# Second-stage prologue reordered: the first item starts before the slice-logit weights are scaled and the attention weights folded

A Trainium2 kernel in raw Bass, reviewed for correctness before it was run.

## The reference

~~~python
import numpy as np
import jax
import jax.numpy as jnp
def _softmax(x, axis=-1):
    return jax.nn.softmax(x, axis=axis)
def _gelu(x):
    return jax.nn.gelu(x, approximate=True)
def _silu(x):
    return jax.nn.silu(x)
def _sigmoid(x):
    return jax.nn.sigmoid(x)
def _layernorm(x, axis=-1, eps=1e-05):
    m = jnp.mean(x, axis=axis, keepdims=True)
    v = jnp.var(x, axis=axis, keepdims=True)
    return (x - m) / jnp.sqrt(v + eps)
def _scatter_add(tgt, idx, src, axis=0):
    return tgt.at[idx].add(src)
def _segment_sum(src, seg, n):
    return jax.ops.segment_sum(src, seg, n)
kernel_name = 'mk_gps_d1_gnn_r8_ab289f'
def setup_inputs(seed: int=0):
    np.random.seed(seed)
    _w = jnp.asarray
    def _rec_inputs():
        import jax
        import jax.numpy as jnp
        _gk = jax.random.key(seed)
        x = -0.0002117 + 1 * jax.random.normal(jax.random.fold_in(_gk, 1), (6250, 256), jnp.float32)
        src = jax.random.randint(jax.random.fold_in(_gk, 2), (100000,), 0, 6250, jnp.int32)
        dst = jnp.minimum((6250 * jax.random.uniform(jax.random.fold_in(_gk, 3), (100000,)) ** 2.0).astype(jnp.int32), 49999)
        _o = jnp.argsort(dst, stable=True)
        src = src[_o]
        dst = dst[_o]
        return (x, src, dst)
    x, src, dst = _rec_inputs()
    def _L0_gnn_setup():
        import jax, jax.numpy as jnp
        import numpy as np
        N_NODES = 12500
        N_EDGES = 400000
        D_IN = 256
        D_OUT = 256
        LEAKY_SLOPE = 0.01
        key = jax.random.key(seed)
        ks = jax.random.split(key, 8)
        s_in = 1.0 / np.sqrt(D_IN)
        s_out = 1.0 / np.sqrt(D_OUT)
        return {'features': jax.random.normal(ks[0], (N_NODES, D_IN), dtype=jnp.float32), 'indices': jax.random.randint(ks[1], (2, N_EDGES), 0, N_NODES, dtype=jnp.int64), 'W_layer': jax.random.uniform(ks[2], (D_OUT, D_IN), jnp.float32, -s_in, s_in), 'b_layer': jax.random.uniform(ks[3], (D_OUT,), jnp.float32, -s_in, s_in), 'w_a1': jax.random.uniform(ks[4], (1, D_OUT), jnp.float32, -s_out, s_out), 'b_a1': jax.random.uniform(ks[5], (1,), jnp.float32, -s_out, s_out), 'w_a2': jax.random.uniform(ks[6], (1, D_OUT), jnp.float32, -s_out, s_out), 'b_a2': jax.random.uniform(ks[7], (1,), jnp.float32, -s_out, s_out)}
    _L0_gnn_all = _L0_gnn_setup()
    _L0_gnn_in = {k: v for k, v in _L0_gnn_all.items() if k in ('W_layer', 'b_layer', 'w_a1', 'b_a1', 'w_a2', 'b_a2')}
    del _L0_gnn_all
    def _L0_mix_setup():
        import jax, jax.numpy as jnp
        import numpy as np
        D_MODEL = 256
        NUM_HEADS = 8
        DEPTH = D_MODEL // NUM_HEADS
        B, L = (32, 512)
        def _feature_map(x):
            return jax.nn.elu(x) + 1.0
        key = jax.random.key(seed)
        ks = jax.random.split(key, 9)
        sc = 1.0 / np.sqrt(D_MODEL)
        return {'x': jax.random.normal(ks[0], (B, L, D_MODEL), dtype=jnp.float32), 'wq': jax.random.normal(ks[1], (D_MODEL, D_MODEL), dtype=jnp.float32) * sc, 'bq': jnp.zeros((D_MODEL,), dtype=jnp.float32), 'wk': jax.random.normal(ks[2], (D_MODEL, D_MODEL), dtype=jnp.float32) * sc, 'bk': jnp.zeros((D_MODEL,), dtype=jnp.float32), 'wv': jax.random.normal(ks[3], (D_MODEL, D_MODEL), dtype=jnp.float32) * sc, 'bv': jnp.zeros((D_MODEL,), dtype=jnp.float32), 'wo': jax.random.normal(ks[4], (D_MODEL, D_MODEL), dtype=jnp.float32) * sc, 'bo': jnp.zeros((D_MODEL,), dtype=jnp.float32)}
    _L0_mix_all = _L0_mix_setup()
    _L0_mix_in = {k: v for k, v in _L0_mix_all.items() if k in ('wq', 'bq', 'wk', 'bk', 'wv', 'bv', 'wo', 'bo')}
    del _L0_mix_all
    def _L0_ffn_setup():
        import jax, jax.numpy as jnp
        import numpy as np
        DIM = 256
        H = 8
        D = 64
        G = 64
        INNER = H * D
        SCALE = D ** (-0.5)
        key = jax.random.key(seed)
        ks = jax.random.split(key, 12)
        B, N = (4, 2048)
        x = jax.random.normal(ks[0], (B, N, DIM), dtype=jnp.float32)
        s = lambda fan_in: 1.0 / np.sqrt(fan_in)
        W_fx = jax.random.normal(ks[1], (DIM, INNER), dtype=jnp.float32) * s(DIM)
        b_fx = jnp.zeros((INNER,), dtype=jnp.float32)
        W_x = jax.random.normal(ks[2], (DIM, INNER), dtype=jnp.float32) * s(DIM)
        b_x = jnp.zeros((INNER,), dtype=jnp.float32)
        A = jax.random.normal(ks[3], (G, D), dtype=jnp.float32)
        Q, _ = jnp.linalg.qr(A.T)
        W_slice = Q[:, :G].astype(jnp.float32)
        b_slice = jnp.zeros((G,), dtype=jnp.float32)
        W_q = jax.random.normal(ks[4], (D, D), dtype=jnp.float32) * s(D)
        W_k = jax.random.normal(ks[5], (D, D), dtype=jnp.float32) * s(D)
        W_v = jax.random.normal(ks[6], (D, D), dtype=jnp.float32) * s(D)
        W_out = jax.random.normal(ks[7], (INNER, DIM), dtype=jnp.float32) * s(INNER)
        b_out = jnp.zeros((DIM,), dtype=jnp.float32)
        temperature = jnp.ones((1, H, 1, 1), dtype=jnp.float32) * 0.5
        return {'x': x, 'W_fx': W_fx, 'b_fx': b_fx, 'W_x': W_x, 'b_x': b_x, 'W_slice': W_slice, 'b_slice': b_slice, 'W_q': W_q, 'W_k': W_k, 'W_v': W_v, 'W_out': W_out, 'b_out': b_out, 'temperature': temperature}
    _L0_ffn_all = _L0_ffn_setup()
    _L0_ffn_in = {k: v for k, v in _L0_ffn_all.items() if k in ('W_fx', 'b_fx', 'W_x', 'b_x', 'W_slice', 'b_slice', 'W_q', 'W_k', 'W_v', 'W_out', 'b_out', 'temperature')}
    del _L0_ffn_all
    return {'x': x, 'src': src, 'dst': dst, 'L0_gnn_W_layer': _L0_gnn_in['W_layer'], 'L0_gnn_b_layer': _L0_gnn_in['b_layer'], 'L0_gnn_w_a1': _L0_gnn_in['w_a1'], 'L0_gnn_b_a1': _L0_gnn_in['b_a1'], 'L0_gnn_w_a2': _L0_gnn_in['w_a2'], 'L0_gnn_b_a2': _L0_gnn_in['b_a2'], 'L0_mix_wq': _L0_mix_in['wq'], 'L0_mix_bq': _L0_mix_in['bq'], 'L0_mix_wk': _L0_mix_in['wk'], 'L0_mix_bk': _L0_mix_in['bk'], 'L0_mix_wv': _L0_mix_in['wv'], 'L0_mix_bv': _L0_mix_in['bv'], 'L0_mix_wo': _L0_mix_in['wo'], 'L0_mix_bo': _L0_mix_in['bo'], 'L0_ffn_W_fx': _L0_ffn_in['W_fx'], 'L0_ffn_b_fx': _L0_ffn_in['b_fx'], 'L0_ffn_W_x': _L0_ffn_in['W_x'], 'L0_ffn_b_x': _L0_ffn_in['b_x'], 'L0_ffn_W_slice': _L0_ffn_in['W_slice'], 'L0_ffn_b_slice': _L0_ffn_in['b_slice'], 'L0_ffn_W_q': _L0_ffn_in['W_q'], 'L0_ffn_W_k': _L0_ffn_in['W_k'], 'L0_ffn_W_v': _L0_ffn_in['W_v'], 'L0_ffn_W_out': _L0_ffn_in['W_out'], 'L0_ffn_b_out': _L0_ffn_in['b_out'], 'L0_ffn_temperature': _L0_ffn_in['temperature']}
def reference(x, src, dst, L0_gnn_W_layer, L0_gnn_b_layer, L0_gnn_w_a1, L0_gnn_b_a1, L0_gnn_w_a2, L0_gnn_b_a2, L0_mix_wq, L0_mix_bq, L0_mix_wk, L0_mix_bk, L0_mix_wv, L0_mix_bv, L0_mix_wo, L0_mix_bo, L0_ffn_W_fx, L0_ffn_b_fx, L0_ffn_W_x, L0_ffn_b_x, L0_ffn_W_slice, L0_ffn_b_slice, L0_ffn_W_q, L0_ffn_W_k, L0_ffn_W_v, L0_ffn_W_out, L0_ffn_b_out, L0_ffn_temperature):
    import jax
    import jax.numpy as jnp
    def _L0_gnn_ref(features, indices, W_layer, b_layer, w_a1, b_a1, w_a2, b_a2):
        import jax, jax.numpy as jnp
        import numpy as np
        N_NODES = 12500
        N_EDGES = 400000
        D_IN = 256
        D_OUT = 256
        LEAKY_SLOPE = 0.01
        n = features.shape[0]
        h = features @ W_layer.T + b_layer
        a1 = (h @ w_a1.T + b_a1)[:, 0]
        a2 = (h @ w_a2.T + b_a2)[:, 0]
        row = indices[0]
        col = indices[1]
        v = jax.nn.leaky_relu(a1[row] + a2[col], negative_slope=LEAKY_SLOPE)
        m = jax.ops.segment_max(v, row, num_segments=n)
        ev = jnp.exp(v - m[row])
        s = jax.ops.segment_sum(ev, row, num_segments=n)
        att = ev / s[row]
        out = jax.ops.segment_sum(att[:, None] * h[col], row, num_segments=n)
        return out
    def _L0_mix_ref(x, wq, bq, wk, bk, wv, bv, wo, bo):
        import jax, jax.numpy as jnp
        import numpy as np
        D_MODEL = 256
        NUM_HEADS = 8
        DEPTH = D_MODEL // NUM_HEADS
        B, L = (32, 512)
        def _feature_map(x):
            return jax.nn.elu(x) + 1.0
        b, l, _ = x.shape
        q = (x @ wq + bq).reshape(b, l, NUM_HEADS, DEPTH)
        k = (x @ wk + bk).reshape(b, l, NUM_HEADS, DEPTH)
        v = (x @ wv + bv).reshape(b, l, NUM_HEADS, DEPTH)
        q = _feature_map(q)
        k = _feature_map(k)
        kv = jnp.einsum('blhd,blhe->bhde', k, v)
        k_sum = jnp.sum(k, axis=1)
        qkv = jnp.einsum('blhd,bhde->blhe', q, kv)
        normalizer = jnp.einsum('blhd,bhd->blh', q, k_sum) + 1e-06
        out = qkv / normalizer[..., None]
        out = out.reshape(b, l, D_MODEL)
        return out @ wo + bo
    def _L0_ffn_ref(x, W_fx, b_fx, W_x, b_x, W_slice, b_slice, W_q, W_k, W_v, W_out, b_out, temperature):
        import jax, jax.numpy as jnp
        import numpy as np
        DIM = 256
        H = 8
        D = 64
        G = 64
        INNER = H * D
        SCALE = D ** (-0.5)
        B, N, _ = x.shape
        fx_mid = (x @ W_fx + b_fx).reshape(B, N, H, D).transpose(0, 2, 1, 3)
        x_mid = (x @ W_x + b_x).reshape(B, N, H, D).transpose(0, 2, 1, 3)
        temp = jnp.clip(temperature, 0.1, 5.0)
        slice_weights = jax.nn.softmax((x_mid @ W_slice + b_slice) / temp, axis=-1)
        slice_norm = slice_weights.sum(axis=2)
        slice_token = jnp.einsum('bhnc,bhng->bhgc', fx_mid, slice_weights)
        slice_token = slice_token / (slice_norm[..., None] + 1e-05)
        q = slice_token @ W_q
        k = slice_token @ W_k
        v = slice_token @ W_v
        attn = jax.nn.softmax(jnp.einsum('bhgc,bhkc->bhgk', q, k) * SCALE, axis=-1)
        out_slice = jnp.einsum('bhgk,bhkc->bhgc', attn, v)
        out_x = jnp.einsum('bhgc,bhng->bhnc', out_slice, slice_weights)
        out_x = out_x.transpose(0, 2, 1, 3).reshape(B, N, INNER)
        return out_x @ W_out + b_out
    edge_index = jnp.stack([src, dst])
    xn = _layernorm(x, axis=-1)
    x = x + _L0_gnn_ref(xn, edge_index, L0_gnn_W_layer, L0_gnn_b_layer, L0_gnn_w_a1, L0_gnn_b_a1, L0_gnn_w_a2, L0_gnn_b_a2) + _L0_mix_ref(xn[None], L0_mix_wq, L0_mix_bq, L0_mix_wk, L0_mix_bk, L0_mix_wv, L0_mix_bv, L0_mix_wo, L0_mix_bo)[0]
    x = x + _L0_ffn_ref(_layernorm(x, axis=-1)[None], L0_ffn_W_fx, L0_ffn_b_fx, L0_ffn_W_x, L0_ffn_b_x, L0_ffn_W_slice, L0_ffn_b_slice, L0_ffn_W_q, L0_ffn_W_k, L0_ffn_W_v, L0_ffn_W_out, L0_ffn_b_out, L0_ffn_temperature)[0]
    return x
_drawn_inputs = setup_inputs
def setup_inputs(seed=0):
    import zlib
    import numpy as np
    out = dict(_drawn_inputs(seed))
    spreads = {'L0_mix_bq': (0.0, 2.0),
     'L0_mix_bk': (0.0, 2.0),
     'L0_mix_bv': (0.0, 0.1),
     'L0_mix_bo': (0.0, 0.1),
     'L0_ffn_b_fx': (0.0, 0.1),
     'L0_ffn_b_x': (0.0, 0.8),
     'L0_ffn_b_slice': (0.0, 2.0),
     'L0_ffn_b_out': (0.0, 0.1),
     'L0_ffn_temperature': (0.5, 0.6)}
    factors = {'L0_gnn_w_a1': 3.868,
     'L0_mix_wq': 8.0,
     'L0_mix_wk': 5.018,
     'L0_mix_wv': 3.007,
     'L0_ffn_W_x': 8.0,
     'L0_ffn_W_slice': 8.0,
     'L0_ffn_W_q': 8.0,
     'L0_ffn_W_k': 8.0}
    for name, (base, spread) in spreads.items():
        noise = np.random.default_rng([zlib.crc32(name.encode()), seed]).standard_normal(out[name].shape)
        drawn = base * np.exp(spread * noise) if base else spread * noise
        out[name] = jnp.asarray(drawn.astype(out[name].dtype))
    for name, factor in factors.items():
        out[name] = (out[name] * factor).astype(out[name].dtype)
    return out
~~~

## The kernel before

This version passed the check below.

Parts that the change does not touch are left out, as marked.

~~~python
from contextlib import ExitStack
import concourse.bass as bass
from concourse import mybir
F32 = mybir.dt.float32
I32 = mybir.dt.int32
BF16 = mybir.dt.bfloat16
F16 = mybir.dt.float16
ALU = mybir.AluOpType
ACT = mybir.ActivationFunctionType
AX = mybir.AxisListType.X
N = 6250
D = 256
E = 100000
R = 125
RP = 126
T = N // R
DC = D // 128
JW = 784
JF = E // 128
BW = 56
NB = JW // BW
SB = 7
NS = JW // SB
SPB = BW // SB
HW = BW // 2
GPB = SPB // 2
GS = 8
GC = 1024 // 128
TW = D + 2
Q = 17
PQ = 2 * Q - 1
PAIR = PQ * 128 // GS
OWN_G, SHARED_G = (Q - 1) * 128 // GS, 128 // GS
REACH = OWN_G + SHARED_G
MOST_G = (E + NB * T * (GS - 1)) // GS
FULL = T // 2
ITEMS = 2 * (FULL + min(FULL, MOST_G // (REACH + 1)) + max(0, MOST_G - FULL * (REACH + 1)) // PAIR)
U = 3
LU = 2 * U
TAIL = T % LU or LU
ITEMS += (TAIL - ITEMS) % LU
DUMP = ITEMS // 2 * PAIR
OWN = 16384.0
SLOTS = 3
EMPTY_W, EMPTY_K = 671, 6
assert 128 * EMPTY_W * EMPTY_K == DUMP * 2 * GS
MIN_ROUNDS, MAX_ROUNDS = (T - TAIL) // LU, (ITEMS - TAIL) // LU
SURE = LU * (MIN_ROUNDS - 1)
assert BW * 128 // GS + T * (GS - 1) // GS + 1 <= 1024
assert DUMP + NB * 1024 < 65536
HEADS = 8
HD = D // HEADS
FH = 8
G = 64
INNER = FH * G
IC = INNER // 128
EPS = 1e-5
LN_EPS = 1e-5
NORM_EPS = 1e-6
SLICE_SCALE = G ** -0.5
# ... lines 61 to 78 left out
def bass_gps(nc, x, src, dst, gnn_W, gnn_b, gnn_wa1, gnn_ba1, gnn_wa2, gnn_ba2,
# ... lines 80 to 82 left out
    with ctx:
        def sem(name):
            return ctx.enter_context(nc.semaphore(name))
        def row(v):
            return v.rearrange("(a d) -> a d", a=1)
        psum = ctx.enter_context(nc.psum_tensor("psum", [128, 8 * 512], F32))
        bank = [psum[:, 512 * i:512 * (i + 1)] for i in range(8)]
        X = ctx.enter_context(nc.sbuf_tensor("X", [R, T, D], F32))
        BIG_W = T * INNER
        REST_W = 14800
        big = ctx.enter_context(nc.sbuf_tensor("big", [128, BIG_W], F32))
        rest = ctx.enter_context(nc.sbuf_tensor("rest", [128, REST_W], F32))
        table = nc.dram_tensor("node_table", [N, TW], F32, kind="Internal").ap()
        sw_store = nc.dram_tensor("slice_weights", [ITEMS + 2, 128, IC * RP], F32, kind="Internal").ap()
        xn_store = nc.dram_tensor("normalised_turned", [T, 128, DC * R], F32, kind="Internal").ap()
        groups = nc.dram_tensor("edge_groups", [DUMP + NB * 1024, 2 * GS], I32, kind="Internal").ap()
# ... lines 99 to 113 left out
        ROW_W = D + 3 + 2 * D
        BK_AT, BO_AT = D + 3, 2 * D + 3
        KEPT_AT = REST_W - DC * D - 2 * DC - (ROW_W + 1) // 2
        MIX_AT = KEPT_AT - DC * D - DC * HEADS - D
        mixing = Arena(rest, MIX_AT, KEPT_AT)
        M = mixing.take(128, DC, D)
# ... lines 120 to 124 left out
        with ExitStack() as _:
# ... lines 126 to 131 left out
            HALF_S = 64
# ... lines 133 to 207 left out
            WT = b.take(128, DC, D + 3)
            W_at = b.at
            ht = b.take(R, 2, TW + 1)
            W = Arena(big, W_at, b.at).take(128, DC, D)
# ... lines 212 to 215 left out
            TURNED_AT, STARTS_AT, ROW_STEPS, KSUM_AT = 256, 384, 10, 260
            UNITS = [[] for _ in range(NB)]
# ... lines 218 to 227 left out
            HOT_FREE = -(-b.at // (BW * T // 2))
            LATE = UNITS[9][0]
# ... lines 230 to 241 left out
            with nc.Block(no_gpsimd_drain=True) as block:
# ... lines 243 to 591 left out
                def _(dve):
# ... lines 593 to 628 left out
                    step(dve.tensor_scalar(srcf, srcf, 4.0, 4.0, ALU.mult, ALU.add))
                    dve.tensor_copy(low2, low.unsqueeze(2).to_broadcast([128, JW, 2])).then_inc(rk, 1)
                    n[0] += 1
                    step(dve.tensor_tensor(high2, srcf.unsqueeze(2).to_broadcast([128, JW, 2]),
# ... lines 633 to 659 left out
                    for to, rows in ((first2, slice(0, HALF_S)), (second2, slice(HALF_S, NS))):
                        n_rows = rows.stop - rows.start
                        dve.tensor_tensor(to[0:n_rows], off_i[rows], lo_i[rows], ALU.subtract).then_inc(offsets_made, 1)
                        dve.tensor_copy(to[HALF_S:HALF_S + n_rows], lo_i[rows]).then_inc(offsets_made, 1)
                    dve.wait_ge(summed, 2)
# ... lines 665 to 690 left out
                    dve.tensor_copy(jump[:, 0:1], goff[:, 0:1]).then_inc(table_part, 1)
                    dve.tensor_tensor(jump[:, 1:T], goff[:, 1:T], goff[:, 0:T - 1], ALU.subtract).then_inc(table_part, 1)
                    dve.tensor_tensor(jump[:, T:T + 1], blk_dump, goff[:, T - 1:T], ALU.subtract).then_inc(table_part, 1)
                    dve.wait_ge(table_part, 4)
                    dve.nop().then_inc(table_ready, 1)
# ... lines 696 to 704 left out
                    def split_places(k):
# ... lines 706 to 711 left out
                        dve.wait_ge(ints, 6 * k + 4)
                        dve.tensor_copy(part2, part_i.unsqueeze(2).to_broadcast([128, BW, 2])).then_inc(ints, 1)
                        dve.tensor_tensor(pos2, pos_a.unsqueeze(2).to_broadcast([128, BW, 2]),
                                          pos_b.unsqueeze(2).to_broadcast([128, BW, 2]), ALU.add).then_inc(ints, 1)
                        dve.wait_ge(ints, 6 * k + 6)
                    def spread(k, h):
# ... lines 718 to 888 left out
        with ExitStack() as _:
            b = Arena(big, 0, BIG_W)
            Gt = b.take(128, U, Q * TW)
            P = b.take(128, U, Q, R)
            O = b.take(128, U, Q, RP, dtype=BF16)
            own_T = b.take(R, Q * 128, dtype=BF16)
            yT = b.take(128, DC, R)
            L = b.take(R, INNER)
# ... lines 897 to 904 left out
            WL = a.take(128, DC, INNER)
# ... lines 906 to 913 left out
            V = a.take(128, R, Q)
# ... lines 915 to 930 left out
            AGG = a.take(R, D + 1)
            sinv, sinv_last = a.take(R, 1), a.take(R, 1)
            GROUPS = [range(g, min(g + 4, Q)) for g in range(0, Q, 4)]
            PARTS = [range(8), range(8, Q)]
            FRESH = [Q, Q - 1]
            TURNS = [range(g, min(g + 8, Q)) for g in range(0, Q, 8)]
            NG = len(TURNS)
# ... lines 938 to 949 left out
            NORM_AT, TURN_AT, MIXED_AT, Q_AT = 64, 128, 256, 260
# ... lines 951 to 963 left out
            SM, SZ, SA, SL = 7, 4, 4, 7
# ... lines 965 to 968 left out
            with nc.Block() as block:
                @block.sync
                def _(sp):
# ... lines 972 to 988 left out
                    with nc.allow_non_contiguous_dma(reason="columns of small vectors"):
                        sp.dma_start(Wx, W_x.rearrange("(c p) n -> p c n", p=128)).then_inc(fw_in, 16)
                        sp.dma_start(Wsl, W_slice).then_inc(fw_in, 16)
                        sp.dma_start(bx, b_x.rearrange("(h j) -> j h", h=FH)).then_inc(fw_in, 16)
                        sp.dma_start(bsl, row(b_slice).to_broadcast([128, G])).then_inc(fw_in, 16)
                        sp.dma_start(temp, temperature.rearrange("a h b c -> (a b c) h").to_broadcast([128, FH])
                                     ).then_inc(fw_in, 16)
# ... lines 996 to 998 left out
                    for to, of in attention_weights:
                        sp.dma_start(to, of).then_inc(aw_in, 16)
                    for i in range(SURE):
                        if i:
# ... lines 1003 to 1035 left out
                def _(pe):
                    more = pe.value_load(rounds, min_val=MIN_ROUNDS, max_val=MAX_ROUNDS)
                    pe.wait_ge(fw_in, 80)
                    for h in range(FH):
                        for c in range(DC):
                            i = h * DC + c
                            mm = pe.transpose(bank[i // 4][0:G, (i % 4) * 128:(i % 4 + 1) * 128],
                                              Wx[:, c, h * G:(h + 1) * G], ident)
                    mm.then_inc(fw_psum, 1)
                    pe.wait_ge(fw_done, 9)
                    for c in range(DC):
                        for h in range(FH):
                            pe.matmul(bank[4 + c][:, h * G:(h + 1) * G], WxT[:, h, c * 128:(c + 1) * 128], Wsl,
                                      start=True, stop=True)
                    for h in range(FH):
                        mm = pe.matmul(bank[6][:, h * G:(h + 1) * G], bx[:, h:h + 1].to_broadcast([G, 128]), Wsl,
                                       start=True, stop=True)
                    mm.then_inc(fw_psum, 1)
                    pe.wait_ge(aw_in, 112)
                    for i, w in enumerate((Wq, Wk, Wv)):
                        mm = pe.transpose(bank[7][0:G, i * G:(i + 1) * G], w, ident[0:G, 0:G])
                    mm.then_inc(fw_psum, 1)
                    pe.wait_ge(folded, 1)
                    pe.matmul(bank[7][0:G, 256:256 + G], turned_w[:, 0, :], turned_w[:, 1, :], start=True, stop=True
                              ).then_inc(fw_psum, 1)
                    for i in range(IC):
                        if i == IC - 1:
                            pe.wait_ge(folded, 2)
                        pe.matmul(bank[(0, 1, 2, 7)[i]][0:G, :], turned_w[:, 2, :],
                                  Wo[:, 2 * i:2 * i + 2, :].rearrange("c h d -> c (h d)"), start=True, stop=True
                                  ).then_inc(fw_psum, 1)
                    pe.wait_ge(fw_done, 19)
                    pe.wait_ge(folded, 2 + IC)
                    for b in range(2):
                        pe.matmul(bank[bSum + b][:, :], zero_row[:, 0:128], zero_row, start=True, stop=False,
                                  skip_group_check=True)
                    pe.matmul(bank[bAgg][0:R, 0:D + 1], zero_row[:, 0:R], zero_row[:, 0:D + 1], start=True,
                              stop=True).then_inc(used[U - 1], 1)
                    bank16 = [bank[i][0:R].bitcast(BF16) for i in bT]
                    pe.wait_ge(s_set, 3)
                    def turn(i, u):
                        pe.wait_ge(s_rows, i + 1)
                        for g, qs in enumerate(TURNS):
                            pe.wait_ge(s_turned, NG * i + g + 1)
                            for j, q in enumerate(qs):
                                mm = pe.transpose(bank16[g][:, j * 128:(j + 1) * 128], O[:, u, q, 0:R], ident16)
                            mm.then_inc(v_turned, 1)
                    def turn_largest(i):
                        pe.wait_ge(s_most, i + 1)
                        pe.transpose(bank[bMost][0:R, 0:128], most, ident).then_inc(s_mostT, 1)
                    def spread(i):
                        pe.wait_ge(s_turned, NG * i + 2 * NG)
                        pe.wait_ge(s_parts, 4 * i + 4)
                        pe.wait_ge(s_cme, i)
                        for q in range(Q):
                            mm = pe.matmul(bank[bMost][:, 128 + 6 * q:128 + 6 * q + 6], own_T[:, q * 128:(q + 1) * 128],
                                           parts.rearrange("p s w -> p (s w)"), start=True, stop=True)
                        mm.then_inc(s_cm, 1)
                    def sum_edges(i, u, odd, of):
                        for qs in of:
# ... lines 1096 to 1102 left out
                            if qs[-1] == Q - 1:
                                mm.then_inc(used[u], 1)
                    def turn_y(n, u, to=bF, freed=0):
                        pe.wait_ge(y_done, n + 1)
                        pe.wait_ge(swT_done, n - freed)
# ... lines 1108 to 1110 left out
                        mm.then_inc(yT_psum, 1)
                    def logits(n, to=bF, yT=yT):
                        pe.wait_ge(yT_done, n + 1)
                        pe.matmul(bank[to][0:R, :], ones3[:, 0:R], bias3, start=True, stop=False)
                        for c in range(DC):
                            mm = pe.matmul(bank[to][0:R, :], yT[:, c, :], WL[:, c, :], start=False, stop=c == DC - 1)
                        mm.then_inc(l_psum, 1)
                    def turn_weights(n, to=bF, L=L):
                        pe.wait_ge(sw_done, n + 1)
                        for c in range(IC):
                            mm = pe.matmul(bank[to][:, c * RP:(c + 1) * RP], L[:, c * 128:(c + 1) * 128], ident_one,
                                           start=True, stop=True)
                        mm.then_inc(swT_psum, 1)
                    def tokens(n, u, L=L, last=False):
                        for c in range(DC):
                            mm = pe.matmul(bank[bSum + c][:, :], y[:, u, c * 128:(c + 1) * 128], L, start=False, stop=last,
# ... lines 1127 to 1152 left out
                    def mix(m):
# ... lines 1154 to 1159 left out
                        mm.then_inc(mix_psum, 1)
                    def step(i, j, k, ahead, final=False):
                        u, n, odd = j % U, 2 * k + j // U, j % 2
                        v, w, nv = (u + 1) % U, (u + 2) % U, n + 1 if u == U - 1 else n
# ... lines 1164 to 1168 left out
                        sum_edges(i, u, odd, GROUPS[:3])
                        turn_inverse(i + 1)
                        turn_weights(i)
                        sum_edges(i, u, odd, GROUPS[3:])
                        spread_inverse(i + 1)
                        if ahead:
                            turn_largest(i + 1)
                        if final:
                            mix(i + 1)
                            turn_y(i + 1, v, bF2, 1)
                            logits(i + 1, bF2, yT2)
                            tokens(i, u)
                            return
                        tokens(i, u)
                        if ahead:
                            queries(i + 2, w, nv)
                        mix(i + 1)
                        turn_y(i + 1, v)
                    queries(1, 1, 0)
                    turn_y(0, 0)
                    pe.matmul(bank[bMix][0:R, MIXED_AT:MIXED_AT + D], zero_row[:, 0:R], zero_row[:, 0:D], start=True,
                              stop=True).then_inc(mix_psum, 1)
                    turn(0, 0)
                    turn_largest(0)
                    for i in range(SURE):
                        step(i, i % LU, i // LU, True)
                    with pe.Fori(MIN_ROUNDS - 1, more) as k:
                        for j in range(LU):
                            step(LU * k + j, j, k, True)
                    for j in range(TAIL):
                        step(LU * more + j, j, more, j < TAIL - 1, j == TAIL - 1)
                    last = LU * more + TAIL
                    turn_y(last + 1, (TAIL + 1) % U, bF, 1)
                    logits(last + 1)
                    turn_weights(last, bF2, L2)
                    tokens(last, TAIL % U, L2)
                    turn_weights(last + 1)
                    tokens(last + 1, (TAIL + 1) % U, L, True)
                    pe.wait_ge(sum_psum, last + 2)
                @block.scalar
                def _(act):
                    act.preload_act_table_set("natural_log_exp_and_others")
# ... lines 1211 to 1218 left out
                    def scores(i, u, part):
# ... lines 1220 to 1222 left out
                        for q in PARTS[part]:
                            act.activation(V[:, :, q], O[:, u, q, 0:R], ACT.Copy, scale=score[:, u, q:q + 1]).then_inc(s_v, 1)
                    def turned_y(n, of=bF, yT=yT, freed=0):
                        act.wait_ge(yT_psum, n + 1)
                        act.wait_ge(l_psum, n - freed)
                        act.copy(yT.rearrange("p c r -> p (c r)"), bank[of][:, 0:DC * R]).then_inc(yT_done, 1)
                    def soft_exp(n, L=L):
                        act.wait_ge(l_sub, n + 1)
# ... lines 1231 to 1234 left out
                    def turned_inverse(m):
                        act.wait_ge(normT_psum, m)
                        act.copy(normT, bank[bMix][0:HEADS, TURN_AT:TURN_AT + R]).then_inc(normT_done, 1)
                    def keep_weights(n, of=bF, swT=swT, freed=0):
                        act.wait_ge(swT_psum, n + 1)
                        act.wait_ge(sw_out, 16 * (n - freed))
                        act.wait_ge(norm_done, n - freed)
                        act.copy(swT.rearrange("p c r -> p (c r)"), bank[of][:, 0:IC * RP]).then_inc(swT_done, 1)
                        act.wait_ge(swT_done, n + 1)
                        act.dma_start(sw_store[bass.ds(n, 1)].rearrange("c p f -> (c p) f"),
# ... lines 1245 to 1250 left out
                    def normalise(i, u):
# ... lines 1252 to 1254 left out
                        act.activation(y[:, u], X[:, tile, :], ACT.Identity, bias=shift2, scale=scale2).then_inc(y_done, 1)
                    def step(i, u, ahead, final=False):
                        act.wait_ge(s_small, SM * i + SM)
                        act.activation(fade, mo, ACT.Exp).then_inc(s_fade, 1)
                        turned_y(i)
                        query_exp(i + 1)
                        act.wait_ge(s_z, SZ * i + SZ)
                        act.activation(weight, z, ACT.Exp).then_inc(s_exp, 1)
                        if ahead:
                            scores(i + 1, (u + 1) % U, 0)
                        soft_exp(i)
                        if ahead:
                            turned(i + 1)
                            scores(i + 1, (u + 1) % U, 1)
                        turned_inverse(i + 1)
                        if final:
                            root(i)
                            normalise(i, (u + 1) % U)
                            keep_weights(i)
                            return
                        keep_weights(i)
                        root(i)
                        normalise(i, (u + 1) % U)
                    act.wait_ge(fw_psum, 3)
                    act.copy(turned_w.rearrange("c i n -> c (i n)"), bank[7][0:G, 0:3 * G]).then_inc(folded, 1)
                    act.wait_ge(fw_psum, 4)
                    act.copy(Wqk, bank[7][0:G, 256:256 + G]).then_inc(folded, 1)
                    for i in range(IC):
                        act.wait_ge(fw_psum, 5 + i)
                        act.copy(Wvo[:, 2 * i:2 * i + 2, :].rearrange("c h d -> c (h d)"), bank[(0, 1, 2, 7)[i]][0:G, :]
                                 ).then_inc(folded, 1)
                    turned(0)
                    for part in range(2):
                        scores(0, 0, part)
                    for i in range(SURE):
                        step(i, i % U, True)
                    with act.Fori(MIN_ROUNDS - 1, more) as k:
                        for j in range(LU):
                            step(LU * k + j, j % U, True)
                    for j in range(TAIL):
                        step(LU * more + j, j % U, j < TAIL - 1, j == TAIL - 1)
                    last = LU * more + TAIL
                    turned_y(last, bF2, yT2, 1)
                    root(last)
                    soft_exp(last, L2)
                    normalise(last, (TAIL + 1) % U)
                    turned_y(last + 1)
                    keep_weights(last, bF2, swT2)
                    soft_exp(last + 1)
                    keep_weights(last + 1, freed=1)
                @block.vector
                def _(dve):
                    more = dve.value_load(rounds, min_val=MIN_ROUNDS, max_val=MAX_ROUNDS)
                    dve.memset(keepf, 0.0).then_inc(used[0], 1)
                    dve.memset(sinv, 0.0).then_inc(used[1], 1)
                    dve.memset(tops, 0.0).then_inc(half_used[0], 1)
                    dve.memset(zs, 0.0).then_inc(half_used[1], 1)
                    dve.memset(most, 0.0).then_inc(s_score, 3 * (U - 1))
                    dve.memset(top, 0.0).then_inc(half_used[2], 1)
                    dve.memset(norm_inv, 0.0).then_inc(q_psum, U)
                    dve.memset(zero_row, 0.0).then_inc(fw_done, 1)
                    dve.memset(slice_norm, 0.0).then_inc(s_set, 1)
                    dve.memset(cm_e, 0.0).then_inc(s_set, 1)
                    dve.memset(norm, 0.0).then_inc(qn_done, U)
                    dve.memset(y[:, 0], 0.0).then_inc(y_done, 1)
                    dve.memset(bias3, 0.0).then_inc(fw_done, 1)
                    dve.memset(ones3, 1.0).then_inc(fw_done, 1)
                    dve.memset(ident_one[:, R:RP], 1.0).then_inc(fw_done, 1)
                    dve.tensor_copy(ident_one[:, 0:R], ident[0:R, 0:R]).then_inc(fw_done, 1)
                    dve.memset(AGG, 0.0).then_inc(s_fin, 1)
                    dve.tensor_copy(ident16, ident).then_inc(s_set, 1)
                    dve.memset(left, 0.0).then_inc(s_turned, NG)
                    dve.tensor_copy(row_id_made, iota_r[:, 1:RP + 1]).then_inc(s_fin, 1)
# ... lines 1328 to 1330 left out
                    dve.wait_ge(s_base, 2)
                    dve.tensor_tensor(base_left, base, base_parts[:, :, 0], ALU.subtract).then_inc(s_base, 1)
                    dve.wait_ge(s_base, 3)
                    dve.tensor_copy(base_parts[:, :, 1], base_left).then_inc(s_base, 1)
                    dve.wait_ge(s_base, 4)
                    dve.tensor_tensor(base_parts[:, :, 2], base_left, base_parts[:, :, 1], ALU.subtract).then_inc(s_base, 1)
                    dve.wait_ge(s_base, 5)
                    dve.wait_ge(s_fin, 2)
                    dve.wait_ge(fw_in, 80)
                    dve.tensor_scalar(temp, temp, 0.1, 5.0, ALU.max, ALU.min).then_inc(s_temp, 1)
                    dve.wait_ge(s_temp, 1)
                    dve.reciprocal(temp, temp).then_inc(s_temp, 1)
                    dve.wait_ge(s_temp, 2)
                    dve.wait_ge(fw_psum, 1)
                    fw = [5]
                    def prepare(ins):
                        fw[0] += 1
                        ins.then_inc(fw_done, 1)
                        dve.wait_ge(fw_done, fw[0])
                    for i in range(4):
                        fw[0] += 1
                        dve.tensor_copy(WxT[:, 2 * i:2 * i + 2, :].rearrange("p h d -> p (h d)"), bank[i][0:G, :]
                                        ).then_inc(fw_done, 1)
                    dve.wait_ge(fw_psum, 2)
                    dve.tensor_copy(row_id_words, row_id_made.bitcast(F32)).then_inc(s_base, 1)
                    dve.wait_ge(s_base, 6)
                    def heads(p):
                        return temp[0:p].unsqueeze(2).to_broadcast([p, FH, G])
                    def split(ap):
                        return ap.rearrange("p (h g) -> p h g", h=FH)
                    for c in range(DC):
                        prepare(dve.tensor_tensor(split(WL[:, c, :]), split(bank[4 + c][:, :]), heads(128), ALU.mult))
                    prepare(dve.tensor_tensor(split(bL), split(bank[6][0:R, :]),
                                              bsl[0:R].unsqueeze(1).to_broadcast([R, FH, G]), ALU.add))
                    prepare(dve.tensor_tensor(split(bL), split(bL), heads(R), ALU.mult))
                    prepare(dve.tensor_copy(bL_part, bL))
                    dve.tensor_copy(bias3[0:1], bL[0:1]).then_inc(fw_done, 1)
                    fw[0] += 1
                    prepare(dve.tensor_tensor(bL_left, bL, bL_part, ALU.subtract))
                    prepare(dve.tensor_copy(bL_part, bL_left))
                    dve.tensor_copy(bias3[32:33], bL_left[32:33]).then_inc(fw_done, 1)
                    fw[0] += 1
                    prepare(dve.tensor_tensor(bias3[64:65], bL_left[64:65], bL_part[64:65], ALU.subtract))
                    assert fw[0] == 19
                    def add_sums(i, done, count):
                        dve.wait_ge(done, count)
                        dve.scalar_tensor_tensor(AGG, AGG, keepf, bank[bAgg][0:R, 0:D + 1], ALU.mult,
                                                 ALU.add).then_inc(s_agg, 1)
                        dve.wait_ge(s_agg, SA * i + 1)
                        dve.tensor_scalar(sinv, AGG[:, D:D + 1], 1e-30, None, ALU.max).then_inc(s_agg, 1)
                        dve.wait_ge(s_agg, SA * i + 2)
                        dve.reciprocal(sinv, sinv).then_inc(s_agg, 1)
                        dve.wait_ge(s_agg, SA * i + 3)
                        dve.tensor_tensor(sinv_last, sinv, is_last[0:R, bass.ds(i, 1)], ALU.mult).then_inc(s_agg, 1)
                    def tile_of(i):
                        return dve.value_load(item_tile[0:1, bass.ds(i, 1)], min_val=0, max_val=T - 1)
                    def inverse_norms(m, ahead):
                        dve.wait_ge(norm_psum, m)
                        if ahead:
                            dve.wait_ge(s_turned, NG * m + 2 * NG)
                        dve.tensor_scalar(norm, bank[bMix][0:R, NORM_AT:NORM_AT + HEADS], NORM_EPS, None, ALU.add
                                          ).then_inc(norm_eps, 1)
# ... lines 1393 to 1410 left out
                    def mix_in(i, tile):
# ... lines 1412 to 1414 left out
                        dve.scalar_tensor_tensor(X[:, tile, :], bank[bMix][0:R, MIXED_AT:MIXED_AT + D],
                                                 is_last[0:R, bass.ds(i, 1)], X[:, tile, :], ALU.mult,
                                                 ALU.add).then_inc(mixed, 1)
                    def add_x(i, tile, final=False):
                        dve.wait_ge(mixed, i + 1)
                        dve.wait_ge(s_agg, SA * i + SA)
# ... lines 1421 to 1442 left out
                    def finish_norm(i):
# ... lines 1444 to 1451 left out
                        dve.scalar_tensor_tensor(shift2, mv[:, 0:1], -1.0, scale2, ALU.mult, ALU.mult).then_inc(ln_step, 1)
                    def soft_below(n, of=bF, L=L, freed=0):
                        dve.wait_ge(l_psum, n + 1)
                        dve.tensor_reduce(top, split(bank[of][0:R, :]), AX, ALU.max).then_inc(l_top, 1)
                        dve.wait_ge(l_top, n + 1)
                        dve.wait_ge(sum_psum, n - freed)
                        dve.tensor_tensor(split(L), split(bank[of][0:R, :]), top.unsqueeze(2).to_broadcast([R, FH, G]),
                                          ALU.subtract).then_inc(l_sub, 1)
                    def soft_total(n, L=L):
                        dve.wait_ge(l_exp, n + 1)
                        dve.tensor_reduce(tot, split(L), AX, ALU.add).then_inc(l_tot, 1)
                    def soft_inverse(n):
                        dve.wait_ge(l_tot, n + 1)
# ... lines 1465 to 1474 left out
                    def mark_rows(i, j, k):
# ... lines 1476 to 1479 left out
                        if odd:
                            dve.tensor_scalar(local[:, Q - 1:Q], codes[:, Q - 1:Q].to_broadcast([128, 1, 2]),
                                              shared_half[:, bass.ds(U * k + j // 2, 1)], None, ALU.subtract).then_inc(s_base, 1)
                        dve.tensor_scalar(local[:, 0:FRESH[odd]], codes[:, 0:FRESH[odd]].to_broadcast([128, FRESH[odd], 2]),
                                          second_half[:, bass.ds(i, 1)], None, ALU.subtract).then_inc(s_local, 1)
                        if odd:
                            dve.wait_ge(s_base, 7 + U * k + j // 2)
# ... lines 1487 to 1492 left out
                    def scores(j, k, part):
# ... lines 1494 to 1500 left out
                        if part and odd:
                            dve.tensor_scalar(score[:, u, hi:Q], before[:, hi:Q, D + 1], a2min, None,
                                              ALU.subtract).then_inc(s_score, 1)
                        dve.tensor_scalar(score[:, u, lo:hi], rows[:, lo:hi, D + 1], a2min, None,
                                          ALU.subtract).then_inc(s_score, 2 if part and not odd else 1)
                    def largest(i):
                        dve.wait_ge(s_v, Q * i + Q)
                        dve.wait_ge(s_mostT, i)
                        dve.tensor_reduce(most, V, AX, ALU.max).then_inc(s_most, 1)
                    def maxima(i):
# ... lines 1511 to 1522 left out
                        small(5, dve.scalar_tensor_tensor(ls, zs, 0.01, zs, ALU.mult, ALU.max))
                        dve.tensor_tensor(mo, ls[:, 1:2], ls[:, 0:1], ALU.subtract).then_inc(s_small, 1)
                        dve.tensor_copy(parts[:, 0, 1:2], ls[:, 0:1]).then_inc(s_parts, 1)
                        dve.wait_ge(s_parts, 4 * i + 2)
                        small(7, dve.tensor_tensor(left, ls[:, 0:1], parts[:, 0, 1:2], ALU.subtract))
                        dve.tensor_copy(parts[:, 1, 1:2], left).then_inc(s_parts, 1)
                        dve.wait_ge(s_parts, 4 * i + 3)
                        dve.tensor_tensor(parts[:, 2, 1:2], left, parts[:, 1, 1:2], ALU.subtract).then_inc(s_parts, 1)
                        return tile
                    def exponents(i, u):
# ... lines 1533 to 1539 left out
                        dve.wait_ge(s_z, SZ * i + 2)
                        dve.tensor_tensor(z, z, cm_e[:, :, 1], ALU.subtract).then_inc(s_z, 1)
                        dve.wait_ge(s_z, SZ * i + 3)
                        dve.tensor_scalar(z, z, 0.0, None, ALU.min).then_inc(s_z, 1)
                    def weigh(i, u):
                        dve.wait_ge(s_exp, i + 1)
                        for q in range(Q):
                            dve.tensor_scalar(P[:, u, q, :], O[:, u, q, 0:R], weight[:, q:q + 1], None,
                                              ALU.mult).then_inc(s_w, 1)
                    def step(i, j, k, ahead, tile=None, final=False):
                        u, n = j % U, 2 * k + j // U
                        v, nv = (u + 1) % U, n + 1 if u == U - 1 else n
# ... lines 1552 to 1564 left out
                        weigh(i, u)
                        inverse_norms(i + 1, ahead)
                        if ahead:
                            scores(following_j, following_k, 1)
                        add_x(i, tile)
                        if ahead:
                            largest(i + 1)
                        if final:
                            finish_norm(i)
                            scale_q(i + 1)
                            add_norm(i)
                            return following
                        add_norm(i)
                        finish_norm(i)
                        scale_q(i + 1)
                        return following
                    mark_rows(0, 0, 0)
                    scores(0, 0, 0)
                    scores(0, 0, 1)
                    largest(0)
                    tile = None
                    for i in range(SURE):
                        tile = step(i, i % LU, i // LU, True, tile)
                    with dve.Fori(MIN_ROUNDS - 1, more) as k:
                        tile = None
                        for j in range(LU):
                            tile = step(LU * k + j, j, k, True, tile)
                    tile = None
                    for j in range(TAIL):
                        tile = step(LU * more + j, j, more, j < TAIL - 1, tile, j == TAIL - 1)
                    last = LU * more + TAIL
                    add_sums(last, used[(TAIL - 1) % U], 2 * more + (TAIL - 1) // U + 2)
                    mix_in(last, tile)
                    add_x(last, tile, True)
                    soft_below(last, bF2, L2, 1)
                    finish_norm(last)
                    soft_total(last, L2)
                    soft_inverse(last)
# ... lines 1603 to 1611 left out
        SW_GROUP = 10
        SW = big[:, 0:T * IC * RP].rearrange("p (t c r) -> p t c r", t=T, c=IC)
        sw_in = [sem(f"sw_in{i}") for i in range(T // SW_GROUP)]
        bSum = 5
        with ExitStack() as _:
# ... lines 1617 to 1620 left out
            Z = a.take(G, FH, D)
# ... lines 1622 to 1625 left out
            OB = 5
# ... lines 1627 to 1630 left out
            with nc.Block() as block:
# ... lines 1632 to 1641 left out
                def _(pe):
# ... lines 1643 to 1660 left out
                    pe.matmul(bank[3][0:G, 0:half], Wqk, sT[:, 0:half], start=True, stop=True)
                    pe.matmul(bank[4][0:G, 0:half], Wqk, sT[:, half:], start=True, stop=True).then_inc(ap, 1)
                    pe.wait_ge(ad, 6)
                    pe.wait_ge(ae, 3)
# ... lines 1665 to 1700 left out
                def _(act):
                    act.copy(tokT[:, 1, :], bank[bSum + 1][:, :]).then_inc(ae, 1)
                    act.wait_ge(ap, 2)
                    act.copy(den_row, bank[0][0:G, :]).then_inc(ae, 1)
                    act.wait_ge(ap, 4)
                    act.copy(sA[:, half:], bank[4][0:G, 0:half]).then_inc(ae, 1)
                    act.wait_ge(ad, 8)
                    act.activation(P, P, ACT.Exp, scale=SLICE_SCALE).then_inc(ae, 1)
                    for i in range(IC):
                        act.wait_ge(ap, (6 + i if i < 2 else 7 + i))
                        act.copy(Z[:, 2 * i:2 * i + 2, :].rearrange("k h d -> k (h d)"), bank[4 + i][0:G, :]).then_inc(ae, 1)
                    act.wait_ge(ad, 12)
                    for i in range(2, IC):
# ... lines 1714 to 1721 left out
                def _(dve):
                    n = [0]
                    def step(ins):
                        n[0] += 1
                        ins.then_inc(ad, 1)
                        dve.wait_ge(ad, n[0])
                    def split(ap_):
                        return ap_.rearrange("p (h g) -> p h g", h=FH)
                    step(dve.tensor_scalar(den, slice_norm, EPS, None, ALU.add))
# ... lines 1731 to 1765 left out
_INS = ["x", "src", "dst", "L0_gnn_W_layer", "L0_gnn_b_layer", "L0_gnn_w_a1", "L0_gnn_b_a1", "L0_gnn_w_a2",
# ... lines 1767 to 1769 left out
def kernel(**inputs):
# ... lines 1771 to 1776 left out
    for name in _INS:
        a = _np.ascontiguousarray(inputs[name])
        arrays[f"in_{name}_dram"] = a
        args.append(nc.dram_tensor(f"in_{name}_dram", a.shape, _mybir.dt.from_np(a.dtype), kind="ExternalInput").ap())
    result = nc.dram_tensor("out_dram", (N, D), F32, kind="ExternalOutput").ap()
# ... lines 1782 to 1785 left out
~~~

## The change

The change shortens the start of the item loop. The first item's one-hot rows, their turn and its first half of scores now run before the slice-logit weights and bias are scaled and before the attention weights are folded. The fold moves into `fold_weights()`, uses only `bank[bF]`, and is evacuated by VectorE instead of ScalarE. ScalarE can therefore go straight to `turned(0)` and the first item's scores while TensorE and VectorE finish the weights.

~~~diff
--- before.py
+++ after.py
@@ -1050,28 +1050,8 @@
                     for h in range(FH):
                         mm = pe.matmul(bank[6][:, h * G:(h + 1) * G], bx[:, h:h + 1].to_broadcast([G, 128]), Wsl,
                                        start=True, stop=True)
                     mm.then_inc(fw_psum, 1)
-                    pe.wait_ge(aw_in, 112)
-                    for i, w in enumerate((Wq, Wk, Wv)):
-                        mm = pe.transpose(bank[7][0:G, i * G:(i + 1) * G], w, ident[0:G, 0:G])
-                    mm.then_inc(fw_psum, 1)
-                    pe.wait_ge(folded, 1)
-                    pe.matmul(bank[7][0:G, 256:256 + G], turned_w[:, 0, :], turned_w[:, 1, :], start=True, stop=True
-                              ).then_inc(fw_psum, 1)
-                    for i in range(IC):
-                        if i == IC - 1:
-                            pe.wait_ge(folded, 2)
-                        pe.matmul(bank[(0, 1, 2, 7)[i]][0:G, :], turned_w[:, 2, :],
-                                  Wo[:, 2 * i:2 * i + 2, :].rearrange("c h d -> c (h d)"), start=True, stop=True
-                                  ).then_inc(fw_psum, 1)
-                    pe.wait_ge(fw_done, 19)
-                    pe.wait_ge(folded, 2 + IC)
-                    for b in range(2):
-                        pe.matmul(bank[bSum + b][:, :], zero_row[:, 0:128], zero_row, start=True, stop=False,
-                                  skip_group_check=True)
-                    pe.matmul(bank[bAgg][0:R, 0:D + 1], zero_row[:, 0:R], zero_row[:, 0:D + 1], start=True,
-                              stop=True).then_inc(used[U - 1], 1)
                     bank16 = [bank[i][0:R].bitcast(BF16) for i in bT]
                     pe.wait_ge(s_set, 3)
                     def turn(i, u):
                         pe.wait_ge(s_rows, i + 1)
@@ -1183,14 +1163,35 @@
                         if ahead:
                             queries(i + 2, w, nv)
                         mix(i + 1)
                         turn_y(i + 1, v)
+                    def fold_weights():
+                        pe.wait_ge(aw_in, 112)
+                        for i, w in enumerate((Wq, Wk, Wv)):
+                            mm = pe.transpose(bank[bF][0:G, i * G:(i + 1) * G], w, ident[0:G, 0:G])
+                        mm.then_inc(fw_psum, 1)
+                        pe.wait_ge(folded, 1)
+                        pe.matmul(bank[bF][0:G, 256:256 + G], turned_w[:, 0, :], turned_w[:, 1, :], start=True, stop=True
+                                  ).then_inc(fw_psum, 1)
+                        for i in range(IC):
+                            pe.wait_ge(folded, 2 + i)
+                            pe.matmul(bank[bF][0:G, :], turned_w[:, 2, :],
+                                      Wo[:, 2 * i:2 * i + 2, :].rearrange("c h d -> c (h d)"), start=True, stop=True
+                                      ).then_inc(fw_psum, 1)
+                        pe.wait_ge(folded, 2 + IC)
+                    turn(0, 0)
+                    pe.wait_ge(fw_done, 19)
+                    for b in range(2):
+                        pe.matmul(bank[bSum + b][:, :], zero_row[:, 0:128], zero_row, start=True, stop=False,
+                                  skip_group_check=True)
+                    pe.matmul(bank[bAgg][0:R, 0:D + 1], zero_row[:, 0:R], zero_row[:, 0:D + 1], start=True,
+                              stop=True).then_inc(used[U - 1], 1)
                     queries(1, 1, 0)
+                    fold_weights()
+                    turn_largest(0)
                     turn_y(0, 0)
                     pe.matmul(bank[bMix][0:R, MIXED_AT:MIXED_AT + D], zero_row[:, 0:R], zero_row[:, 0:D], start=True,
                               stop=True).then_inc(mix_psum, 1)
-                    turn(0, 0)
-                    turn_largest(0)
                     for i in range(SURE):
                         step(i, i % LU, i // LU, True)
                     with pe.Fori(MIN_ROUNDS - 1, more) as k:
                         for j in range(LU):
@@ -1274,16 +1275,8 @@
                             return
                         keep_weights(i)
                         root(i)
                         normalise(i, (u + 1) % U)
-                    act.wait_ge(fw_psum, 3)
-                    act.copy(turned_w.rearrange("c i n -> c (i n)"), bank[7][0:G, 0:3 * G]).then_inc(folded, 1)
-                    act.wait_ge(fw_psum, 4)
-                    act.copy(Wqk, bank[7][0:G, 256:256 + G]).then_inc(folded, 1)
-                    for i in range(IC):
-                        act.wait_ge(fw_psum, 5 + i)
-                        act.copy(Wvo[:, 2 * i:2 * i + 2, :].rearrange("c h d -> c (h d)"), bank[(0, 1, 2, 7)[i]][0:G, :]
-                                 ).then_inc(folded, 1)
                     turned(0)
                     for part in range(2):
                         scores(0, 0, part)
                     for i in range(SURE):
@@ -1350,29 +1343,10 @@
                     for i in range(4):
                         fw[0] += 1
                         dve.tensor_copy(WxT[:, 2 * i:2 * i + 2, :].rearrange("p h d -> p (h d)"), bank[i][0:G, :]
                                         ).then_inc(fw_done, 1)
-                    dve.wait_ge(fw_psum, 2)
                     dve.tensor_copy(row_id_words, row_id_made.bitcast(F32)).then_inc(s_base, 1)
                     dve.wait_ge(s_base, 6)
-                    def heads(p):
-                        return temp[0:p].unsqueeze(2).to_broadcast([p, FH, G])
-                    def split(ap):
-                        return ap.rearrange("p (h g) -> p h g", h=FH)
-                    for c in range(DC):
-                        prepare(dve.tensor_tensor(split(WL[:, c, :]), split(bank[4 + c][:, :]), heads(128), ALU.mult))
-                    prepare(dve.tensor_tensor(split(bL), split(bank[6][0:R, :]),
-                                              bsl[0:R].unsqueeze(1).to_broadcast([R, FH, G]), ALU.add))
-                    prepare(dve.tensor_tensor(split(bL), split(bL), heads(R), ALU.mult))
-                    prepare(dve.tensor_copy(bL_part, bL))
-                    dve.tensor_copy(bias3[0:1], bL[0:1]).then_inc(fw_done, 1)
-                    fw[0] += 1
-                    prepare(dve.tensor_tensor(bL_left, bL, bL_part, ALU.subtract))
-                    prepare(dve.tensor_copy(bL_part, bL_left))
-                    dve.tensor_copy(bias3[32:33], bL_left[32:33]).then_inc(fw_done, 1)
-                    fw[0] += 1
-                    prepare(dve.tensor_tensor(bias3[64:65], bL_left[64:65], bL_part[64:65], ALU.subtract))
-                    assert fw[0] == 19
                     def add_sums(i, done, count):
                         dve.wait_ge(done, count)
                         dve.scalar_tensor_tensor(AGG, AGG, keepf, bank[bAgg][0:R, 0:D + 1], ALU.mult,
                                                  ALU.add).then_inc(s_agg, 1)
@@ -1579,9 +1553,36 @@
                         scale_q(i + 1)
                         return following
                     mark_rows(0, 0, 0)
                     scores(0, 0, 0)
+                    dve.wait_ge(fw_psum, 2)
+                    def heads(p):
+                        return temp[0:p].unsqueeze(2).to_broadcast([p, FH, G])
+                    def split(ap):
+                        return ap.rearrange("p (h g) -> p h g", h=FH)
+                    for c in range(DC):
+                        prepare(dve.tensor_tensor(split(WL[:, c, :]), split(bank[4 + c][:, :]), heads(128), ALU.mult))
+                    prepare(dve.tensor_tensor(split(bL), split(bank[6][0:R, :]),
+                                              bsl[0:R].unsqueeze(1).to_broadcast([R, FH, G]), ALU.add))
+                    prepare(dve.tensor_tensor(split(bL), split(bL), heads(R), ALU.mult))
+                    prepare(dve.tensor_copy(bL_part, bL))
+                    dve.tensor_copy(bias3[0:1], bL[0:1]).then_inc(fw_done, 1)
+                    fw[0] += 1
+                    prepare(dve.tensor_tensor(bL_left, bL, bL_part, ALU.subtract))
+                    prepare(dve.tensor_copy(bL_part, bL_left))
+                    dve.tensor_copy(bias3[32:33], bL_left[32:33]).then_inc(fw_done, 1)
+                    fw[0] += 1
+                    prepare(dve.tensor_tensor(bias3[64:65], bL_left[64:65], bL_part[64:65], ALU.subtract))
+                    assert fw[0] == 19
                     scores(0, 0, 1)
+                    dve.wait_ge(fw_psum, 3)
+                    dve.tensor_copy(turned_w.rearrange("c i n -> c (i n)"), bank[bF][0:G, 0:3 * G]).then_inc(folded, 1)
+                    dve.wait_ge(fw_psum, 4)
+                    dve.tensor_copy(Wqk, bank[bF][0:G, 256:256 + G]).then_inc(folded, 1)
+                    for i in range(IC):
+                        dve.wait_ge(fw_psum, 5 + i)
+                        dve.tensor_copy(Wvo[:, 2 * i:2 * i + 2, :].rearrange("c h d -> c (h d)"), bank[bF][0:G, :]
+                                        ).then_inc(folded, 1)
                     largest(0)
                     tile = None
                     for i in range(SURE):
                         tile = step(i, i % LU, i // LU, True, tile)
~~~

## The check

The check is the build for the chip, then a run in the instruction-level simulator with its race detector on. The run must end, and the outputs must be finite and agree with the reference within bounds. The ways it can end:

A. it passes
B. a data race: two accesses to the same memory (SBUF, PSUM or DRAM) that nothing orders, a PSUM bank conflict among them
C. a semaphore race: a wait that different increments can meet, or an increment or clear that is not ordered with a wait and can change what the wait sees
D. deadlock or hang: instructions wait on each other for ever, whether the build finds the cycle, the simulator stops, or the run times out
E. NaN or inf turns up in an output or on the way
F. wrong values: finite, but they differ from the reference by more than the check allows
G. a read of memory that was never written or still holds another tile's data, or an access out of bounds
H. the build refuses the kernel: no space, an operand or instruction that the hardware rules do not allow, or a check of the builder such as low-precision accumulation
I. the chip stops the program with an error

## The review, before the run

**PSUM layout.** The bank numbers are hidden, so they are inferred here.
- The third stage reads the token sums at `bSum = 5`, which gives banks 5 and 6.
- The third turn group holds one q, or 64 fp32 columns. That fits `NORM_AT = 64`, so `bMix` appears to be the last `bT` bank.
- The old fold wrote banks 0, 1, 2 and 7. The new one retreats to `bF` once `turn(0, 0)` has run. This fits `bT` = 0, 1, 2 and `bF` = 7, leaving 3 and 4 for `bMost` and `bAgg`.

**Early `turn(0, 0)` against live weights.**
- At this point banks 4, 5 and 6 still hold products that VectorE has not read.
- Banks 0 to 3 were emptied before `pe.wait_ge(fw_done, 9)`: five prologue increments plus four copies.
- With `bT` = 0, 1, 2 the turn touches nothing live.
- The writes to `bSum`, `bAgg` and the queries stay behind `pe.wait_ge(fw_done, 19)`.

**Fold ping-pong on `bF`.**
- `fw_psum` reaches 3 after the transposes, 4 after Wqk and 5 to 8 after the four Wvo products. VectorE waits for 3, 4 and `5 + i`.
- `folded` rises 1, 2, then 3 to 6. TensorE waits for 1, `2 + i`, and finally `2 + IC` = 6.
- Every overwrite of the bank follows the copy out of it. `turn_y(0, 0)`, the next writer, follows the last wait.

**`fw_done` count.** 9 + 2 + 3 + 1 + 2 + 1 + 1 = 19, matching the assert and the TensorE wait.

**Deadlock.**
- TensorE's turn needs `s_rows` from `mark_rows(0, 0, 0)`, which now needs only `fw_psum` 1.
- VectorE's `fw_psum` 2 wait is met before TensorE enters the turn.
- TensorE's `folded` waits need VectorE past `scores(0, 0, 1)`, which precedes `turn_largest` in both versions.
- `turn_largest(0)` needs `largest(0)`, which needs 17 `s_v` increments from ScalarE. ScalarE no longer waits on the fold. No cycle appears.

**`bMix` zeroing now follows the turn.**
- ScalarE may still be reading the third turn group. The Trainium skill's PSUM page makes two engines in one bank and quadrant an error even at disjoint columns.
- The order exists: `turned(0)` precedes ScalarE's scores, then `s_v`, `largest(0)`, `s_most`, and `turn_largest(0)` ahead of the zeroing matmul.
- A start flag clears bits and keeps data.
- `mix_psum`, `yT_psum` and `norm_psum` directly cover the readers of what now follows `turn_largest(0)`.

**Queries and `bAgg`.** The relative order is unchanged. VectorE's fold waits now also place `queries(1, 1, 0)` before its `step(0)`.

**Row ids.**
- `row_id_words` is copied through an F32 bitcast, which suggests it sits in PSUM, where by the PSUM page VectorE writes need 4-byte dtypes.
- The old fold could have destroyed it in banks 0, 1, 2 and 7, and a copy into banks 4 to 6 would have overwritten weight products that VectorE had still to read, so bank 3 is likely.
- The copy used to follow `dve.wait_ge(fw_psum, 2)`, which also proved that VectorE's reads of bank 3 had finished. Now only program order separates the read from the overwrite.
- Both are on the in-order VectorE, and a write after a read there should be safe. A strict detector could object.

**SBUF overlays (least trusted).**
- The three big tensors take 53,200 words per partition, about 208 KiB, so the staging tiles probably share space with loop tiles.
- The old order finished the fold before ScalarE wrote `V`, and finished the bias before `mark_rows` wrote `O`. Neither now holds.
- `Wo` over `V` (2048 words against 2125), or the bias temporaries over `V` or `O[:, 0]`, would now race.
- `WxT` over `V` would still be ordered through `v_turned`.
- Staging over `P` (6375 words) would be safe, because `weigh(0)` follows VectorE's wait for `fw_psum` 8. That is the natural home, but the allocation lines are hidden.

**Small points.** `split` and `heads` are defined before any visible caller runs. The VectorE fp32 copies give the same values as the ScalarE ones. The bias split arithmetic is unchanged, and `skip_group_check` on `bSum` stays.

The visible counts all close. The remaining doubt is hidden aliasing and the same-engine overwrite.

Chances: A 67%, B 18%, C 2%, D 5%, E 1%, F 3%, G 2%, H 1%, I 1%.

Forecast: A

## The result

The version failed with a data race.

~~~text
RaceCondition: Single-core race (core 0)
WRITE(psum) without proper synchronization with prior op READ(psum) which is DVE instruction #589, but this WRITE is only synchronized with DVE instructions through #585.
Prior Instruction I-18002 : DVE TensorCopy out=[dt.float32@big_set+14694:[[25600, 64], [1, 512]]] in=[dt.float32@psum_set+1536:[[4096, 64], [1, 512]]]  update:S[fw_done]++1
Current Instruction I-18003 : DVE TensorCopy out=[dt.float32@psum_set+1792:[[4096, 128], [1, 63]]] in=[dt.float32@rest_set+10455:[[14800, 128], [1, 63]]]  update:S[base_step]++1
~~~

## The repair

A later version passed the same check. Against the failing version:

~~~diff
--- before.py
+++ after.py
@@ -1338,18 +1338,19 @@
                     fw = [5]
                     def prepare(ins):
                         fw[0] += 1
                         ins.then_inc(fw_done, 1)
                         dve.wait_ge(fw_done, fw[0])
                     for i in range(4):
                         fw[0] += 1
                         dve.tensor_copy(WxT[:, 2 * i:2 * i + 2, :].rearrange("p h d -> p (h d)"), bank[i][0:G, :]
                                         ).then_inc(fw_done, 1)
+                    dve.wait_ge(fw_done, fw[0])
                     dve.tensor_copy(row_id_words, row_id_made.bitcast(F32)).then_inc(s_base, 1)
                     dve.wait_ge(s_base, 6)
                     def add_sums(i, done, count):
                         dve.wait_ge(done, count)
                         dve.scalar_tensor_tensor(AGG, AGG, keepf, bank[bAgg][0:R, 0:D + 1], ALU.mult,
                                                  ALU.add).then_inc(s_agg, 1)
                         dve.wait_ge(s_agg, SA * i + 1)
                         dve.tensor_scalar(sinv, AGG[:, D:D + 1], 1e-30, None, ALU.max).then_inc(s_agg, 1)
                         dve.wait_ge(s_agg, SA * i + 2)
~~~

## Why

**The fault.** The copy `dve.tensor_copy(row_id_words, row_id_made.bitcast(F32)).then_inc(s_base, 1)` overwrites part of a PSUM bank that the copy just before it reads. After the change, no wait stands between the two.

**The two accesses.** PSUM is one tensor of 4096 fp32 words per partition, in banks of 512.
- The prior read is `psum_set+1536`, 64 partitions by 512 words. 1536 / 512 = 3, so this is `bank[3][0:G, :]`, the `i = 3` trip of `for i in range(4):`, which copies into `WxT`.
- The current write is `psum_set+1792`, 128 partitions by 63 words. 1792 = 1536 + 256, so it covers words 256 to 318 of bank 3. The 63 words are `RP` = 126 sixteen-bit elements seen as fp32, which matches `row_id_words`.
- They overlap on partitions 0 to 63, words 256 to 318. By the transposes' indexing, those words hold head 7, first half of `Wx`.

**What ordered them before.** The old code had `dve.wait_ge(fw_psum, 2)` between the loop and the row-id copy.
- TensorE makes the second `fw_psum` increment only after `pe.wait_ge(fw_done, 9)`.
- `fw_done` is 5 after the prologue: `zero_row`, `bias3`, `ones3` and two writes of `ident_one`. The four bank copies bring it to 9.
- So `fw_psum` at 2 implied that all four copies had completed. The wait looked like a guard for the logit-weight products alone, yet through TensorE it also guarded bank 3.

**What the change did.** It moved that wait, with the weight scaling, to after `scores(0, 0, 0)`. The row-id copy stayed in place. The four copies still increment `fw_done`, but VectorE waits on none of those increments before the overwrite. The following `dve.wait_ge(s_base, 6)` waits for the overwrite itself, which is too late.

The message says the write is synchronized only through DVE instruction #585, while the read is #589. The gap of four fits the four bank copies being #586 to #589, with #585 just before them, covered by `dve.wait_ge(s_temp, 2)`. That numbering is an inference. The message itself shows that nothing after #585 is covered, #589 included.

**The repair.** Its one line is `dve.wait_ge(fw_done, fw[0])`, placed after the loop. `fw[0]` is 9 there, and every increment up to 9 comes from VectorE, so the wait passes only when all four copies are complete. This is a real completion order, not a way to silence the check.

It also keeps the purpose of the change, because VectorE waits for its own copies and not for TensorE's products. Putting the old `fw_psum` wait back before the row-id copy should remove the race too, at the price of part of that early start (not run).

Nothing else in the change was touched, and the repaired version passed. So the fold in `bank[bF]`, the early `turn(0, 0)`, the later zeroing of `bMix` and the SBUF overlays were not faults under this check.

**Not settled.** The run stopped at the race, so the failing version's output values are not shown.

## On a chip

Harm on the chip is not shown: the Trainium skill's page "VectorE: DVE Perf Modes" reports stale data for an unguarded read after a write on the same engine, and says an instruction that is not held may start before the previous one has drained, but it gives no measurement of a write after a read. Its sketch places the drain after the last input has been consumed, which suggests that an overwrite that waits for the drain would come too late to hurt; it does not settle the case of one that is not held. If it did land early, some of head 7's first 63 columns in `WxT` (rows of `Wx`), and from there `WL`, would be wrong.

## The review in hindsight

The review named the cause but chose another letter. It placed `row_id_words` in bank 3 and wrote that the moved wait "also proved that VectorE's reads of bank 3 had finished" and that "Now only program order separates the read from the overwrite." That is the fault the tool reported.

The step that went wrong was the next one: "a write after a read there should be safe." This assumed that the detector takes VectorE's program order as an ordering, although the check runs with its race detector on. The review even added "A strict detector could object" and then gave B only 18%.

The code around the line argued against the assumption. `prepare` waits on `fw_done` after each VectorE step it wraps, and the `base_parts` steps each wait on `s_base`, so at these steps the kernel does not rely on VectorE's program order between dependent instructions. Of these four copies, only the completion counts remained, and VectorE waited for none of them before the overwrite.

The place it trusted least, the SBUF overlays, proved clean, since the repaired version leaves them as they were and passes. Its semaphore counts were right, including 9 and 19 for `fw_done`.

## What to carry to other kernels

Before moving a wait, list everything it ordered, including what it implied through another engine: a wait on TensorE's semaphore can be the only proof that VectorE's own earlier reads completed. Then check each instruction left behind between the wait's old place and its new one for bytes it shares with earlier accesses. Under this race detector, program order on one engine did not order a PSUM write after a read of the same words; a wait on the reader's own completion count did, without also waiting for TensorE's products as the moved wait does.
